# A change to a kernel

A Trainium2 kernel in raw Bass. Each change is traced through the code before it is run; then its result is given, and at the end why.

## The inputs

From the reference program:

~~~python
kernel_name = 'mk_adaln_d1_jaxref_r4_863b99'
~~~

The reference program's inputs, by name, type and shape:

~~~text
L0_attn_x: float32 [8, 1024, 256]
L0_attn_wq: float32 [256, 256]
L0_attn_wk_a: float32 [64, 256]
L0_attn_wk_b: float32 [256, 64]
L0_attn_wv_a: float32 [64, 256]
L0_attn_wv_b: float32 [256, 64]
L0_attn_wo: float32 [256, 256]
L0_ffn_wqkv: float32 [2, 256, 1536]
L0_ffn_q_scale: float32 [2, 64]
L0_ffn_k_scale: float32 [2, 64]
L0_ffn_wo: float32 [2, 512, 256]
L0_ffn_ln_g: float32 [2, 256]
L0_ffn_ln_b: float32 [2, 256]
L0_ffn_w1: float32 [2, 256, 1364]
L0_ffn_b1: float32 [2, 1364]
L0_ffn_w2: float32 [2, 682, 256]
L0_ffn_b2: float32 [2, 256]
L0_c: float32 [8, 256]
L0_wmod: float32 [256, 1536]
~~~

## The kernel

This version passes the check below. Parts that the changes do not touch are left out, as marked.

~~~python
from contextlib import ExitStack
import numpy as np
import concourse.bass as bass
from concourse import mybir
ALU = mybir.AluOpType
ACT = mybir.ActivationFunctionType
AX = mybir.AxisListType
F32 = mybir.dt.float32
BF16 = mybir.dt.bfloat16
F32R = mybir.dt.float32r
I32 = mybir.dt.int32
P = 128
B, N, D = 8, 1024, 256
KT = D // P
NH, HD = 16, 16
LAT = 64
DEPTH, HEADS, DH = 2, 8, 64
WIN = 128
NW = N // WIN
INNER = HEADS * DH
HID = D * 4 * 2 // 3
HB = -(-HID // P)
HL = HID - (HB - 1) * P
QK_SCALE = 8.0
LN_EPS = 1e-5
NORM_FLOOR = 1e-24
CT = 4
CH = CT * P
NC = B * N // CH
MASKED = 3.0e38
# ... lines 31 to 39 left out
RSQRT_INCS = 1 + 3 * RSQRT_STEPS
# ... lines 41 to 44 left out
    def __init__(self, sem, per=1):
        self.sem, self.per, self.k = sem, per, 0
    def upto(self, n, c=None):
        return n * self.per + (self.per if c is None else c)
# ... lines 49 to 65 left out
        self.sems, self.per = sems, per
    def upto(self, n):
        return n // len(self.sems) * self.per + self.per
def constants():
# ... lines 70 to 74 left out
    half = np.arange(0, DH, 2, dtype=f)
# ... lines 76 to 85 left out
    trig = np.concatenate([c * xs * f(-QK_SCALE), c / xs, s * xs * f(-QK_SCALE), s / xs], -1).astype(f)
    trig = trig.reshape(NW, P, 4 * DH)
# ... lines 88 to 90 left out
    mask = np.stack([np.concatenate([prev if w else np.full((P, P), MASKED), own], 1) for w in range(2)])
    return {"ident": ident, "rope": rope, "trig": trig, "mask": mask.astype(f)}
def build(nc, a, out):
    with ExitStack() as ctx:
# ... lines 95 to 100 left out
        x1_d = dram("x1_d", [B, N, D])
        lo_d = [dram(f"lo{s}_d", [B, N, P]) for s in range(2 * DEPTH)]
        hi_d = [dram(f"hi{s}_d", [B, 1 + N, P]) for s in range(2 * DEPTH)]
        trig_d = dram("trig_d", [DEPTH, NW, P, 4 * DH])
        ident = ctx.enter_context(nc.sbuf_tensor("ident", [P, P], F32))
        identb = ctx.enter_context(nc.sbuf_tensor("identb", [P, P], BF16))
        with ExitStack() as first:
            w = {
                "wq": first.enter_context(nc.sbuf_tensor("wqT", [P, KT, D], F32)),
                "wa": first.enter_context(nc.sbuf_tensor("waT", [P, KT, P], F32)),
                "wkb": first.enter_context(nc.sbuf_tensor("wkbT", [P, D], F32)),
                "wvb": first.enter_context(nc.sbuf_tensor("wvbT", [P, D], F32)),
                "wo": first.enter_context(nc.sbuf_tensor("woT", [P, KT, D], F32)),
# ... lines 114 to 128 left out
def rows(x, n):
    flat = x.rearrange("b n c -> (b n) c").rearrange("(q t p) c -> q p t c", p=P, t=CT)
    return flat[bass.ds(n, 1)].rearrange("q p t c -> (q p) t c")
def shifted(x, n, unit):
    per = N // unit
    flat = x[bass.ds(n // per, 1), bass.ds((n % per) * unit, unit), :]
    return flat.rearrange("b (t p) c -> p (b t) c", p=P)
def padded(x, n, unit):
    per = N // unit
    flat = x[bass.ds(n // per, 1), bass.ds((n % per) * unit + 1, unit), :]
    return flat.rearrange("b (t p) c -> p (b t) c", p=P)
def setup(nc, a, ident, identb, w, mod_d, trig_d, hi_d):
    with ExitStack() as ctx:
        def sb(name, shape, dt=F32):
            return ctx.enter_context(nc.sbuf_tensor(name, shape, dt))
        def sem(name):
            return ctx.enter_context(nc.semaphore(name))
# ... lines 146 to 158 left out
        trig = sb("trig_base", [P, NW, 4 * DH])
# ... lines 160 to 163 left out
        loaded, turned, steps, silu, stored = (sem("set_loaded"), sem("set_turned"), sem("set_steps"),
# ... lines 165 to 167 left out
        with nc.Block() as block:
            @block.sync
            def _(sp):
                def load(dst, src):
                    sp.dma_start(dst, src).then_inc(loaded, 16)
                    n_loads[0] += 16
# ... lines 174 to 231 left out
            def _(dve):
# ... lines 233 to 268 left out
                link(nc.vector.tensor_copy(w["wo"][:].rearrange("p k n -> p (k n)"), ps[1][:]))
                link(nc.vector.tensor_copy(w["wa"][:].rearrange("p k n -> p (k n)"), ps[2][:, 0:D]))
# ... lines 271 to 274 left out
                scale, gate = mods[:, 1:6:3, :], mods[:, 2:6:3, :]
# ... lines 276 to 282 left out
def layer_norm_steps(nc, dve, chain, n, steps, x, stats, mv, ve, rstd, tmp):
# ... lines 284 to 298 left out
LN_INCS = 3 + RSQRT_INCS
def projections(nc, x, ident, w, mod_d, parts_d, v_d):
    with ExitStack() as ctx:
        def sb(name, shape, dt=F32):
            return ctx.enter_context(nc.sbuf_tensor(name, shape, dt))
        def sig(name, per=1):
            return Signal(ctx.enter_context(nc.semaphore("pj_" + name)), per)
        def arrivals(name, per, bufs=2):
            return Arrivals([ctx.enter_context(nc.semaphore(f"pj_{name}{p}")) for p in range(bufs)], per)
        R = 4
        xt = sb("pj_x", [P, R, CT, D])
        mrow = sb("pj_mod", [P, R, 2, D])
        stats, mv = sb("pj_stats", [P, CT, 6]), sb("pj_mv", [P, CT, 2])
        ve, rstd, tmp = sb("pj_ve", [P, CT]), sb("pj_rstd", [P, CT]), sb("pj_tmp", [P, CT])
        xn = sb("pj_xn", [P, 2, CT, D])
        hm = sb("pj_hm", [P, 2, CT, D])
# ... lines 315 to 324 left out
        chain = sig("chain", LN_INCS)
        normed = sig("normed")
        modded = sig("modded", 2)
# ... lines 328 to 335 left out
        stored = arrivals("stored", 16 * 7)
# ... lines 337 to 353 left out
        def later(n):
            return not isinstance(n, int) or n >= 2
        def again(n):
            return not isinstance(n, int) or n >= 1
        with nc.Block() as block:
            @block.sync
            def _(sp):
                def load(n, p):
                    if not isinstance(n, int):
                        sp.wait_ge(normed.sem, normed.upto(n - R))
                        sp.wait_ge(modded.sem, modded.upto(n - R))
                    sp.dma_start(xt[:, p], rows(x, n)).then_inc(loaded.sems[p], 16)
                    src = mod_d[bass.ds(n // 2, 1), 0:2, :].to_broadcast([P, 2, D])
                    sp.dma_start(mrow[:, p], src).then_inc(loaded.sems[p], 16)
                def store(n, p):
                    sp.wait_ge(lows.sem, lows.upto(n))
                    for qk in range(2):
                        for part in range(3):
                            dst = parts_d[qk, part].rearrange("(m p) b t -> p m b t", p=P)
                            dst = dst[:, :, bass.ds(n // 2, 1), bass.ds((n % 2) * CH, CH)]
                            sp.dma_start(dst.rearrange("p m b t -> p m (b t)"),
                                         parts[:, p, qk, part]).then_inc(stored.sems[p], 16)
                    sp.wait_ge(v_ready.sem, v_ready.upto(n))
                    sp.dma_start(rows(v_d, n), vs[:, p].rearrange("p t h c -> p t (h c)")).then_inc(stored.sems[p], 16)
# ... lines 378 to 388 left out
            def _(dve):
                nc.vector.memset(vs[:, :, :, :, HD:2 * HD], 1.0).then_inc(ones.sem, 1)
                def stats_of(n, r, steps):
                    if steps[0] == 0:
                        dve.wait_ge(loaded.sems[r], loaded.upto(n))
                    layer_norm_steps(nc, dve, chain, n, steps, xt[:, r], stats, mv, ve[:], rstd[:], tmp[:])
                def normalize(n, r):
                    dve.wait_ge(chain.sem, chain.upto(n))
                    if later(n):
                        dve.wait_ge(modded.sem, modded.upto(n - 2, 1))
                    for t in range(CT):
                        last = nc.vector.tensor_scalar(xn[:, r % 2, t, :], xt[:, r, t, :], mv[:, t, 0:1],
                                                       rstd[:, t:t + 1], ALU.subtract, ALU.mult)
                    last.then_inc(normed.sem, 1)
# ... lines 403 to 450 left out
                def body(n, r, following=True):
                    third(n, r % 2, 0)
                    third(n, r % 2, 1)
                    if following:
                        modulate(n + 2, (r + 2) % R)
# ... lines 456 to 474 left out
                        last = nc.tensor.matmul(pL[:, 0, :], w["wa"][:, k, :], hT[:, p, k, :],
                                                start=(k == 0), stop=(k == KT - 1))
# ... lines 477 to 531 left out
def full_attention(nc, ident, identb, parts_d, v_d, att_d):
# ... lines 533 to 540 left out
    with ExitStack() as ctx:
        def sb(name, shape, dt=F32):
            return ctx.enter_context(nc.sbuf_tensor(name, shape, dt))
        def sem(name):
            return ctx.enter_context(nc.semaphore("fa_" + name))
# ... lines 546 to 570 left out
        stored = Signal(sem("stored"), 16)
# ... lines 572 to 600 left out
        def drive(eng, body):
            body(0, 0)
            with eng.Fori(0, LOOPS) as i:
                for j in range(NB):
                    body(i * NB + 1 + j, (1 + j) % NB)
            for n in range(1 + LOOPS * NB, GROUPS):
                body(n, n % NB)
# ... lines 608 to 611 left out
        with nc.Block() as block:
            @block.sync
            def _(sp):
                def load(n, s):
# ... lines 616 to 634 left out
                def store(n):
                    sp.wait_ge(row_free, divided(n))
                    b, g = n // NG, n % NG
                    dst = att_d[bass.ds(b, 1), :, bass.ds(g * (GH * HD), GH * HD)]
                    sp.dma_start(dst.rearrange("b (k p) c -> p (b k) c", p=P), att[:]).then_inc(stored.sem, 16)
# ... lines 640 to 643 left out
                def body(n, s):
                    if not is_first(n):
                        if not (isinstance(n, int) and n + 2 >= GROUPS):
                            load(n + 2, (s + 2) % NB)
                        store(n - 1)
                    if not is_last(n):
                        max_rows(n + 1, (s + 1) % NB)
# ... lines 651 to 654 left out
            def _(pe):
# ... lines 656 to 716 left out
                def body(n, s):
                    use[0], use[1], use[2] = first_use(n), tile_of(n, s, 0), 0
                    for k in range(KB):
                        rows = step_rows(n, s, k)
# ... lines 721 to 762 left out
            def _(dve):
# ... lines 764 to 811 left out
                def body(n, s):
                    use[0], use[1], use[2] = first_use(n), tile_of(n, s, 0), 0
                    for k in range(KB):
                        rows = step_rows(n, s, k)
# ... lines 816 to 829 left out
def attention_out(nc, x, ident, w, mod_d, att_d, x1_d, lo_dst, hi_dst):
    with ExitStack() as ctx:
        def sb(name, shape, dt=F32):
            return ctx.enter_context(nc.sbuf_tensor(name, shape, dt))
        def sig(name, per=1):
            return Signal(ctx.enter_context(nc.semaphore("ao_" + name)), per)
        def arrivals(name, per, bufs=2):
            return Arrivals([ctx.enter_context(nc.semaphore(f"ao_{name}{p}")) for p in range(bufs)], per)
        R = 4
        at = sb("ao_att", [P, R, CT, D])
# ... lines 840 to 846 stand in the diff
        hm = sb("ao_hm", [P, 2, CT, D])
        pT = ctx.enter_context(nc.psum_tensor("ao_pT", [P, KT, CH], F32))
        pY = ctx.enter_context(nc.psum_tensor("ao_pY", [P, CT, D], F32))
        loaded = arrivals("loaded", 48, R)
        turned, aT_ready, projected = sig("turned"), sig("aT_ready"), sig("projected")
        gated = sig("gated", 2)
# ... lines 853 to 859 stand in the diff
            return not isinstance(n, int) or n >= 1
        def drive(eng, body):
            for n in range(R):
                body(n, n)
            with eng.Fori(1, NC // R) as i:
                for r in range(R):
                    body(i * R + r, r)
        with nc.Block() as block:
            @block.sync
            def _(sp):
                def load(n, p):
                    if not isinstance(n, int):
                        sp.wait_ge(modded.sem, modded.upto(n - R))
                    sp.dma_start(at[:, p], rows(att_d, n)).then_inc(loaded.sems[p], 16)
# ... lines 874 to 895 stand in the diff
                    pe.wait_ge(loaded.sems[r], loaded.upto(n))
# ... lines 897 to 904 left out
                    if again(n):
                        pe.wait_ge(gated.sem, gated.upto(n - 1, 1))
                    for t in range(CT):
                        for k in range(KT):
                            last = nc.tensor.matmul(pY[:, t, :], aT[:, k, t * P:(t + 1) * P], w["wo"][:, k, :],
                                                    start=(k == 0), stop=(k == KT - 1))
                    last.then_inc(projected.sem, 1)
                drive(pe, body)
            @block.scalar
            def _(act):
                def body(n, r):
                    act.wait_ge(turned.sem, turned.upto(n))
                    if again(n):
                        act.wait_ge(projected.sem, projected.upto(n - 1))
                    nc.scalar.copy(aT[:], pT[:]).then_inc(aT_ready.sem, 1)
# ... lines 920 to 945 stand in the diff
                    p = r % 2
                    pool.wait_ge(normed.sem, normed.upto(n))
                    for t_in, t_out, row, op in ((xn, xn, 2, ALU.mult), (xn, hm, 1, ALU.add)):
# ... lines 949 to 955 stand in the diff
                drive(pool, body)
def window_signals(nc, ctx):
    pairs = HEADS // 2
    per = dict(
        x_turned=1, x_high=1, xT_ready=1,
        qk_done=2, v_done=1, v_ready=1,
        squared=2, chain=4, newton=POOL_RSQRT_INCS, scaled=1, rotated=4,
# ... lines 963 to 967 left out
    signals = {name: Signal(ctx.enter_context(nc.semaphore("wa_" + name)), k) for name, k in per.items()}
    for name, bufs, k in (("x_in", WIN_BUFS, 48), ("stored", 2, 32)):
        signals[name] = Arrivals([ctx.enter_context(nc.semaphore(f"wa_{name}{p}")) for p in range(bufs)], k)
    return signals
def window_attention(nc, a, layer, ident, trig_d, src, dst, s):
    TILES = B * NW
    PAIRS = HEADS // 2
    R = WIN_BUFS
# ... lines 976 to 978 left out
    with ExitStack() as ctx:
        def sb(name, shape, dt=F32):
            return ctx.enter_context(nc.sbuf_tensor(f"wa{layer}_{name}", shape, dt))
        def pb(name, shape):
            return ctx.enter_context(nc.psum_tensor(f"wa{layer}_{name}", shape, F32))
        wqkv = sb("wqkv", [P, 2, KT, 3 * INNER], F32R)
        wo = sb("wo", [P, 2, INNER // P, D], F32R)
        wqkv_in = sb("wqkv_in", [P, KT, 3 * INNER])
        wo_in = sb("wo_in", [P, INNER // P, D])
        trig = sb("trig", [P, NW, 4, DH])
        mask = sb("mask", [P, 2, 2 * WIN])
# ... lines 990 to 1009 left out
        gate = sb("gate", [P, PAIRS])
        pQK, pV, pM = pb("pQK", [P, 2, INNER]), pb("pV", [P, INNER]), pb("pM", [P, 512])
        pS, pP, pO = pb("pS", [P, 2, 512]), pb("pP", [P, 512]), pb("pO", [P, PAIRS, P])
# ... lines 1013 to 1019 stand in the diff
        def early(n, k):
            return isinstance(n, int) and n < k
        def within(n):
            return not isinstance(n, int) or 0 <= n < TILES
        def fresh(n, hp):
            return early(n, 1) and layer == 0 and hp < 2
        def drive(eng, body):
            for i in range(NW):
                body(i, i)
            with eng.Fori(1, B) as b:
                for w in range(NW):
                    body(b * NW + w, w)
            for i in range(TILES, TILES + 3):
                body(i, i % NW)
# ... lines 1034 to 1045 stand in the diff
                    sp.dma_start(xs[:, r, 0, :], flat).then_inc(s["x_in"].sems[r], 16)
                    flat = hi_s[bass.ds(b, 1), bass.ds(t * P, P), :].rearrange("b p c -> (b p) c")
                    sp.dma_start(xs[:, r, 1, :], flat).then_inc(s["x_in"].sems[r], 16)
                    flat = hi_s[bass.ds(b, 1), bass.ds(t * P + 1, P), :].rearrange("b p c -> (b p) c")
                    sp.dma_start(xo[:, r, :], flat).then_inc(s["x_in"].sems[r], 16)
                def store(n, p):
                    sp.wait_ge(s["added"].sem, s["added"].upto(g(n)))
                    b, t = n // NW, n % NW
                    flat = lo_t[bass.ds(b, 1), bass.ds(t * P, P), :].rearrange("b p c -> (b p) c")
# ... lines 1055 to 1061 stand in the diff
                        store(i * R + r, r % 2)
                        load(i * R + R + r, r)
                for n in range(TILES - R, TILES):
                    store(n, n % 2)
                sp.wait_ge(s["stored"].sems[0], s["stored"].upto(g(TILES - 2)))
                sp.wait_ge(s["stored"].sems[1], s["stored"].upto(g(TILES - 1)))
            @block.tensor
            def _(pe):
# ... lines 1070 to 1076 left out
                def project(n, j):
                    if j == 2:
# ... lines 1079 to 1084 stand in the diff
                    for i, (k, x, y) in enumerate(products):
                        out = pQK[:, j, :] if j < 2 else pV[:]
                        last = nc.tensor.matmul(out, xT[:, x, k, :], wqkv[:, y, k, j * INNER:(j + 1) * INNER],
# ... lines 1088 to 1092 left out
                def turn_qk(n, j):
# ... lines 1094 to 1102 left out
                    for hp in range(PAIRS):
                        last = nc.tensor.transpose(dst[:, hp * P:(hp + 1) * P],
                                                   qn[:, j, 2 * hp:2 * hp + 2, :].rearrange("p h c -> p (h c)"),
# ... lines 1106 to 1111 stand in the diff
                    if not fresh(n, hp):
                        pe.wait_ge(s["masked"].sem, g(n) * PAIRS + hp - 1)
                    out = pS[:, hp % 2, :].rearrange("p (h w k) -> p h w k", h=2, w=2)
                    for w, kr in enumerate(((r - 1) % R, r % R)):
# ... lines 1116 to 1128 left out
                def values(n, r, hp):
# ... lines 1130 to 1132 left out
                    for w, kr in enumerate(((r - 1) % R, r % R)):
                        for hh in range(2):
                            last = nc.tensor.matmul(pO[hh * DH:(hh + 1) * DH, hp, :], V[:, kr, 2 * hp + hh, :],
# ... lines 1136 to 1149 stand in the diff
                    if within(att):
                        scores(att, r_att, 0)
# ... lines 1152 to 1183 left out
            def _(act):
# ... lines 1185 to 1192 left out
                        act.wait_ge(s["chain"].sem, s["chain"].upto(g(n - 1), j + 1))
# ... lines 1194 to 1224 left out
                def p_out(n, hp):
# ... lines 1226 to 1228 left out
                    nc.scalar.copy(pT[:, hp % 2].rearrange("p h w t -> p (h w t)"),
                                   pP[:]).then_inc(s["pT_ready"].sem, 1)
                def o_out(n):
                    act.wait_ge(s["summed"].sem, s["summed"].upto(g(n)))
                    if not early(n, 1):
                        act.wait_ge(s["projected"].sem, s["projected"].upto(g(n - 1)))
# ... lines 1235 to 1242 stand in the diff
                        x_out(new)
                    if within(end):
# ... lines 1245 to 1268 left out
            def _(pool):
                def weigh(n, p, hp):
# ... lines 1271 to 1273 left out
                    inv = ri[:, p, 2 * hp:2 * hp + 2].unsqueeze(2).to_broadcast([P, 2, 2 * WIN])
                    nc.gpsimd.tensor_tensor(pn[:, hp % 2], pr[:, hp % 2], inv, ALU.mult).then_inc(s["weighted"].sem, 1)
                def newton(n):
                    c = s["newton"]
                    pool.wait_ge(s["chain"].sem, s["chain"].upto(g(n)))
                    for k in range(POOL_RSQRT_INCS):
                        if k > 0:
                            pool.wait_ge(c.sem, c.upto(g(n), k))
# ... lines 1282 to 1287 stand in the diff
                        for hp in range(PAIRS):
                            weigh(i - 2, w % 2, hp)
                    if within(i):
                        newton(i)
                drive(pool, body)
            @block.vector
            def _(dve):
                nc.vector.memset(kT[:], 0.0).then_inc(zeroed, 1)
# ... lines 1296 to 1305 stand in the diff
                        dve.wait_ge(s["exped"].sem, g(n) * PAIRS + hp - 1)
                    nc.vector.memset(gate[:, hp:hp + 1], 0.0)
                    for hh in range(2):
                        h = 2 * hp + hh
                        last = nc.vector.tensor_tensor_reduce(
                            out=sm[:, hp % 2, hh, :], in0=pS[:, hp % 2, hh * 2 * WIN:(hh + 1) * 2 * WIN],
                            in1=mask[:, 0 if w == 0 else 1, :], scale=1.0, scalar=MASKED, op0=ALU.add, op1=ALU.min,
# ... lines 1313 to 1368 left out
                def add(n, r):
                    dve.wait_ge(s["projected"].sem, s["projected"].upto(g(n)))
                    dve.wait_ge(s["x_in"].sems[r], s["x_in"].upto(g(n)))
                    if not early(n, 2):
                        dve.wait_ge(s["stored"].sems[r % 2], s["stored"].upto(g(n - 2)))
                    nc.vector.tensor_tensor(x2[:, r % 2, 0, :], pY[:, 0:P], xs[:, r, 0, :], ALU.add)
                    nc.vector.tensor_tensor(x2[:, r % 2, 1, :], pY[:, P:D], xo[:, r, :],
                                            ALU.add).then_inc(s["added"].sem, 1)
# ... lines 1377 to 1412 left out
def ffn_signals(nc, ctx):
    per = dict(
        chain=LN_INCS, normed=1, biased=2, turned=1, hT_ready=2 * KT, h_split=1,
        gated=HB, lifted=HB, gelu=HB, mixed=HB, u_high=HB, u_split=HB, y_done=1, summed=1, scaled=1, final=1,
# ... lines 1417 to 1421 left out
def feed_forward(nc, a, layer, ident, src, dst, x1_d, mod_d, out, s):
# ... lines 1423 to 1425 left out
    with ExitStack() as ctx:
        def sb(name, shape, dt=F32):
            return ctx.enter_context(nc.sbuf_tensor(f"ff{layer}_{name}", shape, dt))
        w1 = sb("w1", [P, 2, KT, 2, HB * P], F32R)
        w2 = sb("w2", [P, 2, HB, D], F32R)
        w1_in = sb("w1_in", [P, KT, 2, HB * P])
        w2_in = sb("w2_in", [P, HB, D])
        b1 = sb("b1", [P, 2, HB])
        b2 = sb("b2", [P, D])
        lg, lb = sb("lg", [P, KT]), sb("lb", [P, KT])
# ... lines 1436 to 1438 left out
        stats, mv = sb("stats", [P, CT, 6]), sb("mv", [P, CT, 2])
        ve, rstd, tmp = sb("ve", [P, CT]), sb("rstd", [P, CT]), sb("tmp", [P, CT])
# ... lines 1441 to 1447 left out
        if final:
            x1 = sb("x1", [P, 2, CT, D])
# ... lines 1450 to 1452 left out
        pH = ctx.enter_context(nc.psum_tensor(f"ff{layer}_pH", [P, KT, CH], F32))
        pG = ctx.enter_context(nc.psum_tensor(f"ff{layer}_pG", [P, 2, CH], F32))
        pA = ctx.enter_context(nc.psum_tensor(f"ff{layer}_pA", [P, 2, CH], F32))
# ... lines 1456 to 1462 stand in the diff
            return n + base
        def early(n, k):
            return isinstance(n, int) and n < k
        def drive(eng, body):
            for n in range(2):
                body(n, n)
            with eng.Fori(1, NC // 2) as i:
                for p in range(2):
                    body(i * 2 + p, p)
# ... lines 1472 to 1498 stand in the diff
                        sp.wait_ge(s["biased"].sem, s["biased"].upto(g(n - 2)))
                    sp.dma_start(hx[:, p, :, 0:P], rows(lo_s, n)).then_inc(s["x_in"].sems[p], 16)
                    sp.dma_start(hx[:, p, :, P:D], shifted(hi_s, n, CH)).then_inc(s["x_in"].sems[p], 16)
                    sp.dma_start(xo[:, p], padded(hi_s, n, CH)).then_inc(s["x_in"].sems[p], 16)
                def load_last(n, p):
                    if not early(n, 2):
                        sp.wait_ge(s["final"].sem, s["final"].upto(n - 2))
                    sp.dma_start(x1[:, p], rows(x1_d, n)).then_inc(s["last_in"].sems[p], 16)
                    src_ = mod_d[bass.ds(n // 2, 1), 5, :].to_broadcast([P, D])
                    sp.dma_start(gb[:, p, :], src_).then_inc(s["last_in"].sems[p], 16)
                def store(n, p):
                    if final:
                        sp.wait_ge(s["final"].sem, s["final"].upto(n))
                        for half in range(2):
                            sp.dma_start(rows(out, n)[:, 2 * half:2 * half + 2],
                                         yo[:, p, 2 * half:2 * half + 2]).then_inc(s["stored"].sems[p], 16)
                    else:
                        sp.wait_ge(s["summed"].sem, s["summed"].upto(g(n)))
                        sp.dma_start(rows(dst[0], n), y[:, p, :, 0:P]).then_inc(s["stored"].sems[p], 16)
# ... lines 1518 to 1523 stand in the diff
                with sp.Fori(0, NC // 2 - 1) as i:
                    for p in range(2):
                        load(i * 2 + 2 + p, p)
                        store(i * 2 + p, p)
                        if final:
                            load_last(i * 2 + 2 + p, p)
                store(NC - 2, 0)
                store(NC - 1, 1)
                sp.wait_ge(s["stored"].sems[0], s["stored"].upto(g(NC - 2)))
                sp.wait_ge(s["stored"].sems[1], s["stored"].upto(g(NC - 1)))
            @block.vector
            def _(dve):
                nc.vector.memset(w1_in[:, :, :, full:HB * P], 0.0).then_inc(zeroed, 1)
                nc.vector.memset(w2_in[:, HB - 1, :], 0.0).then_inc(zeroed, 1)
                nc.vector.memset(b1[:], 0.0).then_inc(zeroed, 1)
# ... lines 1539 to 1566 left out
                def finish(n, p):
                    dve.wait_ge(s["y_done"].sem, s["y_done"].upto(g(n)))
                    dve.wait_ge(s["biased"].sem, s["biased"].upto(g(n)))
                    if not early(n, 2):
                        if final:
                            dve.wait_ge(s["final"].sem, s["final"].upto(n - 2))
                        else:
                            dve.wait_ge(s["stored"].sems[p], s["stored"].upto(g(n - 2)))
                    nc.vector.tensor_tensor(y[:, p], pY[:], xb[:, p], ALU.add).then_inc(s["summed"].sem, 1)
                NORM_PARTS = (range(0, 1), range(1, 4), range(4, 8), range(8, 12), range(12, LN_INCS + 1))
                def body(n, p, following=True):
                    for j in range(HB):
                        mix(n, j)
                        if following and j < len(NORM_PARTS):
                            norm(n + 1, 1 - p, NORM_PARTS[j])
                    if following:
                        split_h(n + 1, 1 - p)
                    finish(n, p)
# ... lines 1585 to 1593 stand in the diff
                    for p in range(2):
                        body(i * 2 + p, p)
                body(NC - 2, 0)
                body(NC - 1, 1, following=False)
# ... lines 1598 to 1603 stand in the diff
                        pool.wait_ge(s["summed"].sem, s["summed"].upto(g(n - 2)))
                    for half, x in ((0, hx[:, p, :, 0:P]), (1, xo[:, p])):
                        nc.gpsimd.tensor_tensor(xb[:, p, :, half * P:(half + 1) * P], x,
                                                b2[:, half * P:(half + 1) * P].unsqueeze(1).to_broadcast([P, CT, P]),
                                                ALU.add).then_inc(s["biased"].sem, 1)
                    for j in range(HB):
                        pool.wait_ge(s["u_high"].sem, s["u_high"].upto(g(n), j + 1))
                        nc.gpsimd.tensor_tensor(u[:, 1, j, :], uF[:, j % 2, :], u[:, 0, j, :].bitcast(F32),
                                                ALU.subtract).then_inc(s["u_split"].sem, 1)
                    if final:
# ... lines 1614 to 1617 left out
                        nc.gpsimd.tensor_tensor(yg[:], y[:, p], gb[:, p, :].unsqueeze(1).to_broadcast([P, CT, D]),
                                                ALU.mult).then_inc(s["scaled"].sem, 1)
                        pool.wait_ge(s["scaled"].sem, s["scaled"].upto(n))
                        if not early(n, 2):
                            pool.wait_ge(s["stored"].sems[p], s["stored"].upto(g(n - 2)))
# ... lines 1623 to 1625 left out
            def _(pe):
# ... lines 1627 to 1636 left out
                def up(n, p):
                    pe.wait_ge(s["h_split"].sem, s["h_split"].upto(g(n)))
                    for j in range(HB):
                        for half, ps, done, freed in ((1, pG, "gated", "gelu"), (0, pA, "lifted", "mixed")):
                            if not (early(n, 1) and layer == 0 and j < 2):
                                pe.wait_ge(s[freed].sem, g(n) * HB + j - 1)
# ... lines 1643 to 1648 left out
                def down(n, p):
                    if not early(n, 1):
                        pe.wait_ge(s["summed"].sem, s["summed"].upto(g(n - 1)))
                    for j in range(HB):
                        pe.wait_ge(s["u_split"].sem, s["u_split"].upto(g(n), j + 1))
                        for t in range(CT):
                            for i, (x, y) in enumerate(SPLIT_PRODUCTS):
                                last = nc.tensor.matmul(pY[:, t, :], u[:, x, j, t * P:(t + 1) * P], w2[:, y, j, :],
                                                        start=(j == 0 and i == 0 and t % 2 == 0),
# ... lines 1658 to 1664 stand in the diff
                    down(n, n)
                with pe.Fori(0, NC // 2 - 2) as i:
# ... lines 1667 to 1670 left out
                up(NC - 2, 0)
                turn(NC - 1, 1)
                down(NC - 2, 0)
                up(NC - 1, 1)
                down(NC - 1, 1)
# ... lines 1676 to 1683 stand in the diff
                        act.wait_ge(s["h_split"].sem, s["h_split"].upto(g(n - 1)))
                    if not early(n, 2):
                        act.wait_ge(s["lifted"].sem, s["lifted"].upto(g(n - 2)))
                    for k in range(KT):
                        for dst_ in (hF[:, k, :], hT[:, p, 0, k, :]):
                            nc.scalar.activation(dst_, pH[:, k, :], ACT.Identity, bias=lb[:, k:k + 1],
                                                 scale=lg[:, k:k + 1]).then_inc(s["hT_ready"].sem, 1)
                def gelu(n, j):
                    act.wait_ge(s["gated"].sem, s["gated"].upto(g(n), j + 1))
                    if not (early(n, 1) and layer == 0 and j < 2):
                        act.wait_ge(s["mixed"].sem, g(n) * HB + j - 1)
                    nc.scalar.activation(gl[:, j % 2, :], pG[:, j % 2, :], ACT.Gelu,
                                         bias=b1[:, 1, j:j + 1]).then_inc(s["gelu"].sem, 1)
# ... lines 1697 to 1701 left out
                def body(n, p, following=True):
                    gelu(n, 0)
                    for j in range(1, HB):
                        gelu(n, j)
                        u_high(n, j - 1)
                    u_high(n, HB - 1)
                    if following:
                        h_out(n + 1, 1 - p)
# ... lines 1710 to 1735 left out
~~~

## The check

Each version is built for the chip and then run in the instruction-level simulator with its race detector on. The run must end, and the outputs must be finite and agree with the reference within bounds. A version can fail by a data race, a semaphore race, a deadlock, NaN or inf, wrong values, a read of memory that it has not written, or a refusal by the build. The simulator fills memory that was never written with NaN and refuses most reads of bytes that still belong to an earlier tile.

## Change 1, to the kernel above

~~~diff
--- before.py
+++ after.py
@@ -840,7 +840,7 @@
         xt = sb("ao_x", [P, R, CT, D])
         mrow = sb("ao_mod", [P, R, 3, D])
         aT = sb("ao_aT", [P, KT, CH])
-        x1 = sb("ao_x1", [P, 2, CT, D])
+        x1 = sb("ao_x1", [P, R, CT, D])
         stats, mv = sb("ao_stats", [P, CT, 6]), sb("ao_mv", [P, CT, 2])
         ve, rstd, tmp = sb("ao_ve", [P, CT]), sb("ao_rstd", [P, CT]), sb("ao_tmp", [P, CT])
         xn = sb("ao_xn", [P, 2, CT, D])
@@ -853,7 +853,7 @@
         chain = sig("chain", LN_INCS)
         normed = sig("normed")
         modded = sig("modded", 2)
-        stored = arrivals("stored", 48)
+        stored = arrivals("stored", 48, R)
         def later(n):
             return not isinstance(n, int) or n >= 2
         def again(n):
@@ -874,22 +874,22 @@
                     sp.dma_start(xt[:, p], rows(x, n)).then_inc(loaded.sems[p], 16)
                     src = mod_d[bass.ds(n // 2, 1), 2:5, :].to_broadcast([P, 3, D])
                     sp.dma_start(mrow[:, p], src).then_inc(loaded.sems[p], 16)
-                def store(n, p):
+                def store(n, r):
                     sp.wait_ge(gated.sem, gated.upto(n))
-                    sp.dma_start(rows(x1_d, n), x1[:, p]).then_inc(stored.sems[p], 16)
+                    sp.dma_start(rows(x1_d, n), x1[:, r]).then_inc(stored.sems[r], 16)
                     sp.wait_ge(modded.sem, modded.upto(n))
-                    sp.dma_start(rows(lo_dst, n), hm[:, p, :, 0:P]).then_inc(stored.sems[p], 16)
-                    sp.dma_start(padded(hi_dst, n, CH), hm[:, p, :, P:D]).then_inc(stored.sems[p], 16)
+                    sp.dma_start(rows(lo_dst, n), hm[:, r % 2, :, 0:P]).then_inc(stored.sems[r], 16)
+                    sp.dma_start(padded(hi_dst, n, CH), hm[:, r % 2, :, P:D]).then_inc(stored.sems[r], 16)
                 for n in range(R):
                     load(n, n)
                 with sp.Fori(0, NC // R - 1) as i:
                     for r in range(R):
-                        store(i * R + r, r % 2)
+                        store(i * R + r, r)
                         load(i * R + R + r, r)
                 for n in range(NC - R, NC):
-                    store(n, n % 2)
-                sp.wait_ge(stored.sems[0], stored.upto(NC - 2))
-                sp.wait_ge(stored.sems[1], stored.upto(NC - 1))
+                    store(n, n % R)
+                for n in range(NC - R, NC):
+                    sp.wait_ge(stored.sems[n % R], stored.upto(n))
             @block.tensor
             def _(pe):
                 def body(n, r):
@@ -920,26 +920,46 @@
                 drive(act, body)
             @block.vector
             def _(dve):
-                def body(n, r):
-                    p = r % 2
+                def gate(n, r):
                     dve.wait_ge(loaded.sems[r], loaded.upto(n))
                     dve.wait_ge(projected.sem, projected.upto(n))
-                    if later(n):
-                        dve.wait_ge(stored.sems[p], stored.upto(n - 2))
-                    gate = mrow[:, r, 0, :].unsqueeze(1).to_broadcast([P, CT, D])
-                    nc.vector.tensor_tensor(x1[:, p], pY[:], gate, ALU.mult).then_inc(gated.sem, 1)
+                    if not (isinstance(n, int) and n < R):
+                        dve.wait_ge(stored.sems[r], stored.upto(n - R))
+                    row = mrow[:, r, 0, :].unsqueeze(1).to_broadcast([P, CT, D])
+                    nc.vector.tensor_tensor(x1[:, r], pY[:], row, ALU.mult).then_inc(gated.sem, 1)
+                def add(n, r):
                     dve.wait_ge(gated.sem, gated.upto(n, 1))
-                    nc.vector.tensor_tensor(x1[:, p], x1[:, p], xt[:, r], ALU.add).then_inc(gated.sem, 1)
-                    dve.wait_ge(gated.sem, gated.upto(n))
-                    layer_norm_steps(nc, dve, chain, n, range(LN_INCS), x1[:, p], stats, mv, ve[:], rstd[:], tmp[:])
+                    nc.vector.tensor_tensor(x1[:, r], x1[:, r], xt[:, r], ALU.add).then_inc(gated.sem, 1)
+                def stats_of(n, r, steps):
+                    if steps[0] == 0:
+                        dve.wait_ge(gated.sem, gated.upto(n))
+                    layer_norm_steps(nc, dve, chain, n, steps, x1[:, r], stats, mv, ve[:], rstd[:], tmp[:])
+                def normalize(n, r):
                     dve.wait_ge(chain.sem, chain.upto(n))
                     if later(n):
-                        dve.wait_ge(modded.sem, modded.upto(n - 2, 1))
+                        dve.wait_ge(modded.sem, modded.upto(n - 2))
                     for t in range(CT):
-                        last = nc.vector.tensor_scalar(xn[:, p, t, :], x1[:, p, t, :], mv[:, t, 0:1],
+                        last = nc.vector.tensor_scalar(xn[:, r % 2, t, :], x1[:, r, t, :], mv[:, t, 0:1],
                                                        rstd[:, t:t + 1], ALU.subtract, ALU.mult)
                     last.then_inc(normed.sem, 1)
-                drive(dve, body)
+                def body(n, r, following=True):
+                    stats_of(n, r, range(0, 6))
+                    if following:
+                        gate(n + 1, (r + 1) % R)
+                    stats_of(n, r, range(6, 8))
+                    if following:
+                        add(n + 1, (r + 1) % R)
+                    stats_of(n, r, range(8, LN_INCS))
+                    normalize(n, r)
+                gate(0, 0)
+                add(0, 0)
+                for n in range(R):
+                    body(n, n)
+                with dve.Fori(1, NC // R - 1) as i:
+                    for r in range(R):
+                        body(i * R + r, r)
+                for n in range(NC - R, NC):
+                    body(n, n % R, following=n + 1 < NC)
             @block.gpsimd
             def _(pool):
                 def body(n, r):
@@ -949,7 +969,7 @@
                         if row == 1:
                             pool.wait_ge(modded.sem, modded.upto(n, 1))
                             if later(n):
-                                pool.wait_ge(stored.sems[p], stored.upto(n - 2))
+                                pool.wait_ge(stored.sems[(r - 2) % R], stored.upto(n - 2))
                         nc.gpsimd.tensor_tensor(t_out[:, p], t_in[:, p],
                                                 mrow[:, r, row, :].unsqueeze(1).to_broadcast([P, CT, D]),
                                                 op).then_inc(modded.sem, 1)
@@ -1013,7 +1033,9 @@
         pX, pY = pM[:, 0:D], pM[:, D:2 * D]
         w_in = ctx.enter_context(nc.semaphore(f"wa{layer}_w_in"))
         zeroed = ctx.enter_context(nc.semaphore(f"wa{layer}_zeroed"))
+        w_high = ctx.enter_context(nc.semaphore(f"wa{layer}_w_high"))
         w_split = ctx.enter_context(nc.semaphore(f"wa{layer}_w_split"))
+        wo_split = ctx.enter_context(nc.semaphore(f"wa{layer}_wo_split"))
         W_LOADS = 4
         def g(n):
             return n + base
@@ -1034,12 +1056,6 @@
         with nc.Block() as block:
             @block.sync
             def _(sp):
-                for dst_, src_ in ((wqkv_in[:], a["L0_ffn_wqkv"][layer].rearrange("(k p) n -> p k n", p=P)),
-                                   (wo_in[:], a["L0_ffn_wo"][layer].rearrange("(k p) n -> p k n", p=P)),
-                                   (trig[:].rearrange("p w a c -> p w (a c)"),
-                                    trig_d[layer].rearrange("w p c -> p w c")),
-                                   (mask[:], a["mask"].rearrange("w p c -> p w c"))):
-                    sp.dma_start(dst_, src_).then_inc(w_in, 16)
                 def load(n, r):
                     b, t = n // NW, n % NW
                     flat = lo_s[bass.ds(b, 1), bass.ds(t * P, P), :].rearrange("b p c -> (b p) c")
@@ -1055,7 +1071,14 @@
                     sp.dma_start(flat, x2[:, p, 0, :]).then_inc(s["stored"].sems[p], 16)
                     flat = hi_t[bass.ds(b, 1), bass.ds(t * P + 1, P), :].rearrange("b p c -> (b p) c")
                     sp.dma_start(flat, x2[:, p, 1, :]).then_inc(s["stored"].sems[p], 16)
-                for n in range(R):
+                load(0, 0)
+                for dst_, src_ in ((wqkv_in[:], a["L0_ffn_wqkv"][layer].rearrange("(k p) n -> p k n", p=P)),
+                                   (wo_in[:], a["L0_ffn_wo"][layer].rearrange("(k p) n -> p k n", p=P)),
+                                   (trig[:].rearrange("p w a c -> p w (a c)"),
+                                    trig_d[layer].rearrange("w p c -> p w c")),
+                                   (mask[:], a["mask"].rearrange("w p c -> p w c"))):
+                    sp.dma_start(dst_, src_).then_inc(w_in, 16)
+                for n in range(1, R):
                     load(n, n)
                 with sp.Fori(0, TILES // R - 1) as i:
                     for r in range(R):
@@ -1079,6 +1102,8 @@
                         pe.wait_ge(s["xT_ready"].sem, s["xT_ready"].upto(g(n)))
                         if not early(n, 2):
                             pe.wait_ge(s["k_ready"].sem, s["k_ready"].upto(g(n - 2)))
+                    if isinstance(n, int) and n == 0:
+                        pe.wait_ge(w_split, (2, 3, 1)[j])
                     if j == 0 and not early(n, 1):
                         pe.wait_ge(s["scaled"].sem, s["scaled"].upto(g(n - 1)))
                     products = [(k, x, y) for k in range(KT) for x, y in SPLIT_PRODUCTS]
@@ -1106,6 +1131,8 @@
                                                    ident[:])
                     last.then_inc(s["q_turned" if j == 0 else "k_turned"].sem, 1)
                 def scores(n, r, hp):
+                    if isinstance(n, int) and n == 0:
+                        pe.wait_ge(zeroed, 2)
                     if hp == 0:
                         pe.wait_ge(s["q_ready"].sem, s["q_ready"].upto(g(n)))
                         pe.wait_ge(s["k_ready"].sem, s["k_ready"].upto(g(n)))
@@ -1136,14 +1163,14 @@
                                                     pT[:, hp % 2, hh, w, :], start=(w == 0), stop=(w == 1))
                     last.then_inc(s["summed"].sem, 1)
                 def project_out(n):
+                    if isinstance(n, int) and n == 0:
+                        pe.wait_ge(wo_split, 1)
                     pe.wait_ge(s["o_ready"].sem, s["o_ready"].upto(g(n)))
                     products = [(hp, x, y) for hp in range(PAIRS) for x, y in SPLIT_PRODUCTS]
                     for i, (hp, x, y) in enumerate(products):
                         last = nc.tensor.matmul(pY, oT[:, x, hp, :], wo[:, y, hp, :],
                                                 start=(i == 0), stop=(i == len(products) - 1))
                     last.then_inc(s["projected"].sem, 1)
-                pe.wait_ge(w_split, 4)
-                pe.wait_ge(zeroed, 2)
                 def body(i, w):
                     new, mid, att, end = i, i - 1, i - 2, i - 3
                     r_att, r_end = w - 2, w - 3
@@ -1235,8 +1262,10 @@
                     nc.scalar.copy(oT[:, 0], pO[:]).then_inc(s["o_high"].sem, 1)
                 act.wait_ge(zeroed, 2)
                 act.wait_ge(w_in, 16 * W_LOADS)
-                nc.scalar.copy(wqkv[:, 0], wqkv_in[:]).then_inc(w_split, 1)
-                nc.scalar.copy(wo[:, 0], wo_in[:]).then_inc(w_split, 1)
+                for j in (2, 0, 1):
+                    cols = slice(j * INNER, (j + 1) * INNER)
+                    nc.scalar.copy(wqkv[:, 0, :, cols], wqkv_in[:, :, cols]).then_inc(w_high, 1)
+                nc.scalar.copy(wo[:, 0], wo_in[:]).then_inc(w_high, 1)
                 def body(i, w):
                     new, mid, att, end = i, i - 1, i - 2, i - 3
                     if within(new):
@@ -1282,6 +1311,9 @@
                         dst_, x, y, op = ((rt, rn, rn, ALU.mult), (rt, rt, ss, ALU.mult),
                                           (rt, three_halves, rt, ALU.subtract), (rn, rn, rt, ALU.mult))[k % 4]
                         nc.gpsimd.tensor_tensor(dst_[:], x[:], y[:], op).then_inc(c.sem, 1)
+                pool.wait_ge(w_in, 16 * W_LOADS)
+                pool.wait_ge(w_high, 4)
+                nc.gpsimd.tensor_tensor(wo[:, 1], wo_in[:], wo[:, 0].bitcast(F32), ALU.subtract).then_inc(wo_split, 1)
                 pool.wait_ge(zeroed, 3)
                 def body(i, w):
                     if within(i - 2):
@@ -1296,10 +1328,11 @@
                 nc.vector.memset(V[:, R - 1], 0.0).then_inc(zeroed, 1)
                 nc.vector.memset(three_halves[:], 1.5).then_inc(zeroed, 1)
                 dve.wait_ge(w_in, 16 * W_LOADS)
-                dve.wait_ge(w_split, 2)
-                nc.vector.tensor_tensor(wqkv[:, 1], wqkv_in[:], wqkv[:, 0].bitcast(F32),
-                                        ALU.subtract).then_inc(w_split, 1)
-                nc.vector.tensor_tensor(wo[:, 1], wo_in[:], wo[:, 0].bitcast(F32), ALU.subtract).then_inc(w_split, 1)
+                for i, j in enumerate((2, 0, 1)):
+                    cols = slice(j * INNER, (j + 1) * INNER)
+                    dve.wait_ge(w_high, i + 1)
+                    nc.vector.tensor_tensor(wqkv[:, 1, :, cols], wqkv_in[:, :, cols],
+                                            wqkv[:, 0, :, cols].bitcast(F32), ALU.subtract).then_inc(w_split, 1)
                 def masks(n, w, hp):
                     dve.wait_ge(s["scored"].sem, s["scored"].upto(g(n), hp + 1))
                     if not fresh(n, hp):
@@ -1456,7 +1489,9 @@
         pY = ctx.enter_context(nc.psum_tensor(f"ff{layer}_pY", [P, CT, D], F32))
         w_in = ctx.enter_context(nc.semaphore(f"ff{layer}_w_in"))
         zeroed = ctx.enter_context(nc.semaphore(f"ff{layer}_zeroed"))
-        w_split = ctx.enter_context(nc.semaphore(f"ff{layer}_w_split"))
+        w_high = ctx.enter_context(nc.semaphore(f"ff{layer}_w_high"))
+        w1_split = ctx.enter_context(nc.semaphore(f"ff{layer}_w1_split"))
+        w2_split = ctx.enter_context(nc.semaphore(f"ff{layer}_w2_split"))
         full = (HB - 1) * P
         LOADS = 11
         def g(n):
@@ -1472,27 +1507,6 @@
         with nc.Block() as block:
             @block.sync
             def _(sp):
-                sp.wait_ge(zeroed, 3)
-                loads = [
-                    (w2_in[:, 0:HB - 1, :], a["L0_ffn_w2"][layer, 0:full].rearrange("(k p) n -> p k n", p=P)),
-                    (w2_in[0:HL, HB - 1, :], a["L0_ffn_w2"][layer, full:HID]),
-                    (b2[:], a["L0_ffn_b2"][layer:layer + 1, :].to_broadcast([P, D])),
-                ]
-                for half in range(2):
-                    loads.append((w1_in[:, :, half, 0:HID],
-                                  a["L0_ffn_w1"][layer, :, half * HID:(half + 1) * HID]
-                                  .rearrange("(k p) n -> p k n", p=P)))
-                for d_, s_ in loads:
-                    sp.dma_start(d_, s_).then_inc(w_in, 16)
-                with nc.allow_non_contiguous_dma(reason="short vectors, once per layer"):
-                    for half in range(2):
-                        row = a["L0_ffn_b1"][layer, half * HID:(half + 1) * HID]
-                        sp.dma_start(b1[:, half, 0:HB - 1],
-                                     row[0:full].rearrange("(k p) -> p k", p=P)).then_inc(w_in, 16)
-                        sp.dma_start(b1[0:HL, half, HB - 1:HB],
-                                     row[full:HID].rearrange("(p k) -> p k", k=1)).then_inc(w_in, 16)
-                    sp.dma_start(lg[:], a["L0_ffn_ln_g"][layer].rearrange("(k p) -> p k", p=P)).then_inc(w_in, 16)
-                    sp.dma_start(lb[:], a["L0_ffn_ln_b"][layer].rearrange("(k p) -> p k", p=P)).then_inc(w_in, 16)
                 def load(n, p):
                     if not early(n, 2):
                         sp.wait_ge(s["normed"].sem, s["normed"].upto(g(n - 2)))
@@ -1518,6 +1532,27 @@
                         sp.dma_start(padded(dst[1], n, CH), y[:, p, :, P:D]).then_inc(s["stored"].sems[p], 16)
                 load(0, 0)
                 load(1, 1)
+                sp.wait_ge(zeroed, 3)
+                loads = [
+                    (w2_in[:, 0:HB - 1, :], a["L0_ffn_w2"][layer, 0:full].rearrange("(k p) n -> p k n", p=P)),
+                    (w2_in[0:HL, HB - 1, :], a["L0_ffn_w2"][layer, full:HID]),
+                    (b2[:], a["L0_ffn_b2"][layer:layer + 1, :].to_broadcast([P, D])),
+                ]
+                for half in range(2):
+                    loads.append((w1_in[:, :, half, 0:HID],
+                                  a["L0_ffn_w1"][layer, :, half * HID:(half + 1) * HID]
+                                  .rearrange("(k p) n -> p k n", p=P)))
+                for d_, s_ in loads:
+                    sp.dma_start(d_, s_).then_inc(w_in, 16)
+                with nc.allow_non_contiguous_dma(reason="short vectors, once per layer"):
+                    for half in range(2):
+                        row = a["L0_ffn_b1"][layer, half * HID:(half + 1) * HID]
+                        sp.dma_start(b1[:, half, 0:HB - 1],
+                                     row[0:full].rearrange("(k p) -> p k", p=P)).then_inc(w_in, 16)
+                        sp.dma_start(b1[0:HL, half, HB - 1:HB],
+                                     row[full:HID].rearrange("(p k) -> p k", k=1)).then_inc(w_in, 16)
+                    sp.dma_start(lg[:], a["L0_ffn_ln_g"][layer].rearrange("(k p) -> p k", p=P)).then_inc(w_in, 16)
+                    sp.dma_start(lb[:], a["L0_ffn_ln_b"][layer].rearrange("(k p) -> p k", p=P)).then_inc(w_in, 16)
                 if final:
                     load_last(0, 0)
                     load_last(1, 1)
@@ -1585,9 +1620,8 @@
                 norm(0, 0, range(LN_INCS + 1))
                 split_h(0, 0)
                 dve.wait_ge(w_in, 16 * LOADS)
-                dve.wait_ge(w_split, 2)
-                nc.vector.tensor_tensor(w1[:, 1], w1_in[:], w1[:, 0].bitcast(F32), ALU.subtract).then_inc(w_split, 1)
-                nc.vector.tensor_tensor(w2[:, 1], w2_in[:], w2[:, 0].bitcast(F32), ALU.subtract).then_inc(w_split, 1)
+                dve.wait_ge(w_high, 2)
+                nc.vector.tensor_tensor(w2[:, 1], w2_in[:], w2[:, 0].bitcast(F32), ALU.subtract).then_inc(w2_split, 1)
                 for n in range(2):
                     body(n, n)
                 with dve.Fori(1, NC // 2 - 1) as i:
@@ -1598,6 +1632,8 @@
             @block.gpsimd
             def _(pool):
                 pool.wait_ge(w_in, 16 * LOADS)
+                pool.wait_ge(w_high, 1)
+                nc.gpsimd.tensor_tensor(w1[:, 1], w1_in[:], w1[:, 0].bitcast(F32), ALU.subtract).then_inc(w1_split, 1)
                 def body(n, p):
                     pool.wait_ge(s["x_in"].sems[p], s["x_in"].upto(g(n)))
                     if not early(n, 2):
@@ -1658,7 +1694,8 @@
                                                         stop=(j == HB - 1 and i == len(SPLIT_PRODUCTS) - 1 and t % 2 == 1))
                     last.then_inc(s["y_done"].sem, 1)
                 turn(0, 0)
-                pe.wait_ge(w_split, 4)
+                pe.wait_ge(w1_split, 1)
+                pe.wait_ge(w2_split, 1)
                 for n in range(2):
                     up(n, n)
                     turn(n + 1, (n + 1) % 2)
@@ -1676,8 +1713,8 @@
             @block.scalar
             def _(act):
                 act.wait_ge(w_in, 16 * LOADS)
-                nc.scalar.copy(w1[:, 0], w1_in[:]).then_inc(w_split, 1)
-                nc.scalar.copy(w2[:, 0], w2_in[:]).then_inc(w_split, 1)
+                nc.scalar.copy(w1[:, 0], w1_in[:]).then_inc(w_high, 1)
+                nc.scalar.copy(w2[:, 0], w2_in[:]).then_inc(w_high, 1)
                 def h_out(n, p):
                     act.wait_ge(s["turned"].sem, s["turned"].upto(g(n)))
                     if not early(n, 1):
~~~

### Trace

1. Hunks in order.
 - `attention_out`: `x1` goes from 2 to R=4 slots, and `stored` from 2 to 4 semaphores of 48.
 - SP `store` indexes `x1[:, r]`, `hm[:, r % 2]` and `stored.sems[r]`. The tail waits on four semaphores.
 - DVE `body` is split into `gate`, `add`, `stats_of` and `normalize`, with gate/add one chunk ahead.
 - Pool waits on `stored.sems[(r - 2) % R]`.
 - `window_attention`: new `w_high` and `wo_split`. `load(0,0)` goes before the weight loads. The PE waits move into `project`, `scores` and `project_out`. ACT copies `wqkv` in three column parts, DVE splits them, and Pool splits `wo`.
 - `feed_forward`: `w_high`, `w1_split` and `w2_split` replace `w_split`. The weight loads come after `load(0,0)`, `load(1,1)`. Pool splits `w1`, DVE splits `w2`.

2. Space for `x1`. Two more slots of 4·256·4 bytes add 8 KiB per partition. The printed large buffers are at 16, xt 16, mrow 12, aT 4, x1 16, xn 8 and hm 8, together 80 KiB. `woT` is 2 KiB. The sum is far under about 208 KiB.

3. `stored` counts. `upto(n)` is `n // 4 * 48 + 48`. Chunk 0 gives 48 on semaphore 0 and chunk 4 gives 96. Each store makes three increments of 16 on `sems[r]`. NC is 8192/512 = 16. The SP loop runs i=0..2 with stores 0..11 and loads 4..15, then stores 12..15. The tail waits for 192 on each semaphore, which is 4 chunks × 48.

4. Can stores of chunks n and n-4 mix on one semaphore and meet a wait early? Store(n) starts after `gated.upto(n)`. Gate(n) came after `dve.wait_ge(stored.sems[r], stored.upto(n - R))`. So chunk n adds nothing until all 48 of n-4 have arrived. The Pool wait for n-2 uses slot (r-2)%4. For n=4, r=0 it is semaphore 2 at 48, which is chunk 2. For n=5 it is semaphore 3. Correct slot and value.

5. DVE trips. `gate(0,0)`, `add(0,0)`, then body 0..3 as integers, Fori i=1,2 for 4..11, then 12..15, the last with following=False. Body 3 calls `gate(4, 0)`: integer 4 is not below R, so it waits semaphore 0 ≥ 48. Body 15 skips the lookahead. The gates cover 0..15 once each, and gated increments stay in order gate(n), add(n), gate(n+1).

6. Could the lookahead deadlock? Body n at gate(n+1) needs loaded(n+1), projected(n+1) and stored(n-3). Load(n+1) follows store(n-3) on SP and needs modded(n-3), whose normalize already ran. Pool at n-3 needs stored(n-5), equally behind. PE for n+1 needs `gated.upto(n,1)`, which was incremented in body n-1. No link points to normalize(n).

7. Overwrites in the lookahead. Gate(n+1) writes `x1` slot (r+1)%4, last read by normalize(n-3) and store(n-3), and the latter is waited for. `add` waits `gated.upto(n, 1)` before updating in place. `xt` and `mrow` slots reload only after modded(n-4), which follows normed(n-4), hence the gate and the add. PE may rewrite `pY` only after the gate's increment.

8. `xn` slot n%2. Pool reads it twice, the second time to make `hm`. The old wait `upto(n - 2, 1)` covered only the first op and leaned on stored(n-2), which is gone from DVE. The new `modded.upto(n - 2)` covers both. `hm` reuse is held by Pool's own stored(n-2) wait.

9. Single `stats`, `mv`, `rstd`. Before, gated(n+1) was incremented after normalize(n); now it is incremented earlier. Does bn work of n+1 overwrite `mv` while normalize(n) reads it? Normalize waits the whole chain(n), so `stats`, `ve` and `tmp` have finished use. For `mv` and `rstd`, the write follows normalize on the same DVE, which the Trainium skill's PSUM page describes as a strict FIFO, and first comes the stats step. The chain waits within `layer_norm_steps` are left out. The stepwise call already serves projections and FFN. The split 0..5, 6..7, 8..LN_INCS-1 covers every step. FFN's `range(12, LN_INCS + 1)` indicates that LN_INCS is above 8, though RSQRT_STEPS itself is not printed.

10. Window weights. ACT increments `w_high` 1, 2, 3 for columns j=2, 0, 1 and then 4 for `wo`. DVE at i waits i+1 and splits the same columns, making `w_split` 1, 2, 3. PE asks `(2, 3, 1)[j]`: j=0 needs 2, j=1 needs 3, j=2 needs 1. All match. The high half is covered through DVE's own wait.

11. `wo`: Pool waits w_in 64 and `w_high` 4, writes `wo[:, 1]`, and increments `wo_split`. `project_out(0)` happens at i=3, in the unrolled 0..7, so n is the integer 0. Both operands are SBUF and legal for Pool, and FFN's `u[:, 1, j, :]` split uses the same form with `.bitcast(F32)`.

12. The removed `zeroed` wait on PE covered `kT` and `V[:, R-1]`. `scores(0, ..)` waits zeroed 2 before the first read of `kT`, and `values` reads V after scores. ACT, which writes into these later, still waits zeroed 2. Pool still waits 3 before `three_halves`. PE's early x transposes need only x_in and `ident`.

13. Window SP order. `load(0,0)` touches `xs` and `xo` slot 0 only; then 4 weight loads make 64, then loads 1..R-1. Nothing among these transfers waits on compute, so ACT's w_in wait is met. `mask` and `trig` on DVE remain behind its w_in wait. Startup chain: DVE memsets → ACT copies → DVE splits → PE project. Pool's `wo` split needs ACT's copies. No cycle.

14. FFN. `load(0)` and `load(1)` skip their waits by `early(n, 2)` and touch `hx` and `xo`. `zeroed` 3 still precedes every load over the memset areas. There are 3+2+4+2 = 11 loads, equal to LOADS. ACT makes `w_high` 1 for w1 and 2 for w2. Pool waits 1 and reads w1; DVE waits 2 and reads w2. PE waits both splits before `up(0)`. `w1[:, 1]` has 2·2·768 elements on both sides.

15. FFN startup cycle? DVE norm(0) → PE turn(0) → ACT h_out(0), after its copies → DVE split_h(0) → w2 split → PE. Pool's w1 split depends on the weight loads (`w_in`) and on ACT's w1 copy. No wait points back. The old `w_split` mixed ACT and DVE increments; the new counters each have one writer.

16. Weighing. No printed line gives a fault. The riskiest access is the early DVE write of `x1` slot (r+1)%4, closed by `dve.wait_ge(stored.sems[r], stored.upto(n - R))`; next is the reuse of `mv`, which rests partly on left-out chain waits. The arithmetic is unchanged. The forecast is that the version passes.

Verdict before the run: it passes the check (chance of passing: 89 in 100).

### Result

The version passed the check.

## Why change 1 passed

A near version failed with a data race:

~~~text
RaceCondition: Single-core race (core 0)
WRITE(ao_xn) without proper synchronization with prior op READ(ao_xn) which is Pool instruction #71, but this WRITE is only synchronized with Pool instructions through #70.
Prior Instruction I-10522 :  PL TensorTensor wait:S[ao_modded]>=1 out=[dt.float32@ao_hm_set:[[2048, 128], [1, 1024]]] in=[dt.float32@ao_xn_set:[[2048, 128], [1, 1024]], dt.float32@ao_mod_set+256:[[3072, 128], [0, 4], [1, 256]]] op=AluOpType.add  update:S[ao_modded]++1
[cut]
~~~

From that version to this one:

~~~diff
--- before.py
+++ after.py
@@ -938,5 +938,5 @@
                     dve.wait_ge(chain.sem, chain.upto(n))
                     if later(n):
-                        dve.wait_ge(modded.sem, modded.upto(n - 2, 1))
+                        dve.wait_ge(modded.sem, modded.upto(n - 2))
                     for t in range(CT):
                         last = nc.vector.tensor_scalar(xn[:, r % 2, t, :], x1[:, r, t, :], mv[:, t, 0:1],
~~~

The delicate place is the two-slot `xn`. DVE normalizes chunk n into `xn[:, r % 2, ...]`, which Pool read for chunk n-2, the second time to form `hm`. The earlier kernel waited only for `modded.upto(n - 2, 1)`, the first Pool operation. It was safe because its DVE body also waited for `stored.upto(n - 2)`, and SP's `store` issues the `hm` transfers only after both `modded` increments. This change moves DVE to `stored.upto(n - R)` ahead of each gate. By normalize(n), the newest gate is at most n+1 and vouches at most for the stores of chunk n-3; for n=2 no gate has waited for a store yet.

The passing line `dve.wait_ge(modded.sem, modded.upto(n - 2))` closes this: for n=2 it asks for 2. The near version asked for 1. Its message names a Pool add reading `ao_xn` and writing `ao_hm`, itself waiting for `ao_modded` ≥ 1, as #71, with the DVE write ordered only through #70. The operands match the second Pool operation of chunk 0, so the writer is likely normalize(2), though the message does not name it. The rule comes from code and message: a slot's rewrite must be ordered after its last reader completes, here by a wait that counts that reader's increment.

The trace in hindsight. The forecast was right. Step 8 decided it: it saw that DVE's stored(n-2) wait had gone and that the new wait covers both Pool operations. Step 16 ranked the `x1` slot first, while the near run shows `xn` as the exposed buffer; step 8 had already closed it. Step 9 rested partly on left-out chain waits and on FIFO order, which alone does not prove completion. Step 12 rested on unprinted PE and ACT lines. The pass settles the `mv` and startup doubts for the simulator only; on a chip they are not run.

To carry over. When a lookahead or deeper buffering weakens a wait on an output store, list the other buffers that wait protected indirectly. Each two-slot scratch buffer then needs its rewrite ordered after its last reader, directly or through other waits, not only after the first of two operations.
